# A change to a kernel

A Trainium2 kernel in raw Bass. Each change is traced through the code before it is run; then its result is given, and at the end why.

## The inputs

From the reference program:

~~~python
kernel_name = 'mk_lm_tower_d1_tok_ids512_r4_9efc51'
~~~

The reference program's inputs, by name, type and shape:

~~~text
x: int32 [32, 128]
itok_BS_0_21: int32 [32, 128]
L0_tok_W_embed: float32 [22, 128]
L0_tok_W_proj: float32 [128, 128]
L0_tok_b_proj: float32 [128]
L0_tok_W_gap: float32 [256]
L0_tok_b_gap: float32 [1]
L0_attn_Wq: float32 [8, 16]
L0_attn_Wk: float32 [8, 16]
L0_attn_Wv: float32 [8, 16, 16]
L0_attn_Wm: float32 [128, 128]
L0_ffn_Wg: float32 [128, 8]
L0_ffn_W: float32 [8, 128, 512]
L0_ffn_V: float32 [8, 128, 512]
L0_ffn_W2: float32 [8, 512, 128]
~~~

## The kernel

This version passes the check below. Parts that the changes do not touch are left out, as marked.

~~~python
import concourse.bass as bass
from concourse import mybir
from contextlib import ExitStack
def tower(nc, tok_x, tok_y, we_t, w_proj, b_proj, w_gap, b_gap, iota66, wqk_pl, wv_bd, w_m, w_g, w_up, v_up, w_down,
          eye, below, head_mask, row_consts, rank8, region0, out):
    f32 = mybir.dt.float32
    i32 = mybir.dt.int32
    ALU = mybir.AluOpType
    ACT = mybir.ActivationFunctionType
    AX = mybir.AxisListType
    NB, T, E = 32, 128, 128
    NV = we_t.shape[1]
    H = T // 2
    ROWS = 26
# ... lines 15 to 29 left out
    with ctx:
        def sb(name, shape, dt=f32):
            return ctx.enter_context(nc.sbuf_tensor(name, shape, dt))
        def pb(name, shape, dt=f32):
            return ctx.enter_context(nc.psum_tensor(name, shape, dt))
        def sem(name):
            return ctx.enter_context(nc.semaphore(name))
        th_dram = nc.dram_tensor("th_dram", (2, NB, T, T), f32).ap()
        g_dram = nc.dram_tensor("g_dram", (2, NB, T, T), f32).ap()
        x_dram = nc.dram_tensor("x_dram", (2, NB, T, T), f32).ap()
        REG = NB * T + 128
        NX, F = 8, 512
        FC = F // 128
        NH, HD = 8, 16
        NQ = NB // 4
        TILES = 2 * NB * T // 128 + NX - 1
# ... lines 46 to 52 stand in the diff
        xd_dram = nc.dram_tensor("xd_dram", (NX * REG + 128, ROW), f32).ap()
        y_dram = nc.dram_tensor("y_dram", (2 * NB * T, E), f32).ap()
        fr, bf16 = mybir.dt.float32r, mybir.dt.bfloat16
        V3 = 3 * NV
        wet_sb = sb("wet_sb", [E, NV])
        wproj_sb = sb("wproj_sb", [E, E])
        bproj_sb = sb("bproj_sb", [E, 1])
        wgap_sb = sb("wgap_sb", [E, 2])
        bgap_sb = sb("bgap_sb", [128, 1])
# ... lines 62 to 67 stand in the diff
        h1 = thf
        wqk_sb = sb("wqk_sb", [E, 32])
        wm_sb = sb("wm_sb", [E, E])
        wg_sb = sb("wg_sb", [E, NX])
        eye_sb = sb("eye_sb", [128, 128])
        below_sb = sb("below_sb", [128, 128], bf16)
        ones_sb = sb("ones_sb", [128, 128], bf16)
        mask_sb = sb("mask_sb", [128, NH])
# ... lines 76 to 78 left out
        run = sb("run", [128, NB + 1, NX])
        tokf = sb("tokf", [128, 2, NB])
# ... lines 81 to 83 left out
        ps = pb("ps", [128, 8, 512])
# ... lines 85 to 88 left out
        at, parts = 0, []
        for shape in ((2, 2, H), (2, H), (RT, H + 1), (RT, H + 1), (STEPS, H), (RING, H), (ROWS, 3, H)):
# ... lines 91 to 93 left out
            part = D[:, at:at + size]
            at += size
# ... lines 96 to 98 left out
        free = D[:, at - (RING + 3 * ROWS) * H:at]
        tokx = TH[0:V3, SKEW:SKEW + NB * T // H, :].rearrange("p a c -> p (a c)").bitcast(i32)
        toky = free[0:NV, 0:NB * T].bitcast(i32)
        gy = free[0:V3, 0:NB * T // 2].bitcast(bf16)
        ohx, ohy = (free[0:n, NB * T * k // 2:NB * T * (k + 1) // 2].bitcast(bf16) for k, n in ((2, V3), (3, NV)))
# ... lines 104 to 113 left out
        tokid = al("tokid", [128, 2, NB], i32)
# ... lines 115 to 120 left out
        cnt = al("cnt", [NV, 2, 4, NB])
        thr = al("thr", [T, NB, T])
# ... lines 123 to 131 left out
        h0q = [sb(f"h0q{k}", [T, 4, T]) for k in range(2)]
        gb = sb("gb", [T, 4, T])
        xf = sb("xf", [T, 4, T])
        xb = sb("xb", [T, 4, T])
        stage = [sb(f"stage{k}", [128, F]) for k in range(2)]
# ... lines 137 to 144 stand in the diff
        qk_hi = sb("qk_hi", [128, 128], fr)
        qk_x = sb("qk_x", [128, 128])
# ... lines 147 to 153 stand in the diff
        r1 = sb("r1", [128, 2, 2, 4])
        var = sb("var", [128, 2, 2, 4])
# ... lines 156 to 162 stand in the diff
        ohk = sb("ohk", [128, 2, 4, NX])
        msk = sb("msk", [128, 4, NX], bf16)
        top = sb("top", [128, 2, 4])
        first = sb("first", [128, 4])
        gate = sb("gate", [128, 2, 4])
        ranks = sb("ranks", [128, 2 * 4 * NX])
        rank = sb("rank", [128, 4, NX])
        slotf = sb("slotf", [128, 2, 4])
        slot = sb("slot", [128, NQ, 2, 4], i32)
        tilesf = sb("tilesf", [128, TILES])
        tilf = sb("tilf", [128, 2, TILES])
# ... lines 174 to 180 stand in the diff
        hid = [sq[1][:, F * k:F * k + F] for k in range(2)]
        hidt = xnt
        dest = sb("dest", [128, 4], i32)
        rowgate = sb("rowgate", [128, 4])
        ya = [sq[q // 2][:, 512 * (q % 2):512 * (q % 2) + 512].rearrange("p (b j) -> p b j", j=T)
              for q in range(NQ - 2)] + [t[:, :, :] for t in x1]
        yb = [t.rearrange("p (b j) -> p b j", j=T) if len(t.shape) == 2 else t for t in
              [pt[0][:, 0:512], pt[0][:, 512:1024], pt[1][:, 0:512], pt[1][:, 512:1024],
# ... lines 189 to 231 left out
        s_const = sem("s_const")
        s_consts = sem("s_consts")
        s_ldq = [sem(f"s_ldq{q}") for q in range(NQ)]
        s_half = sem("s_half")
        s_h0 = sem("s_h0")
        s_ldx = [sem(f"s_ldx{q}") for q in range(NQ)]
# ... lines 238 to 244 left out
        s_xnt = sem("s_xnt")
# ... lines 246 to 248 left out
        s_d = sem("s_d")
        s_sq = sem("s_sq")
        s_mn = sem("s_mn")
        s_p = sem("s_p")
        s_ptp = sem("s_ptp")
# ... lines 254 to 262 stand in the diff
        s_x3c = sem("s_x3c")
        s_x3tp = sem("s_x3tp")
        s_x3t = sem("s_x3t")
        s_lgp = sem("s_lgp")
        s_df = sem("s_df")
# ... lines 268 to 288 left out
        s_yl = [sem(f"s_yl{q}") for q in range(NQ)]
# ... lines 290 to 292 left out
        def need(eng, s, n):
            if n > 0:
                eng.wait_ge(s, n)
        def shifted(t, row, rows, second):
            a = t[:, row:row + rows, 0:H]
            return bass.AP(tensor=a.tensor, offset=a.offset, ap=[a.ap[0], [H + 1, rows], [1, second], [1, H]])
# ... lines 299 to 311 left out
        def weights_of(s):
            bank = 1 + s % 6
            return ps[:, bank, 0:3 * H].rearrange("p (a c) -> p a c", c=H)
        def beside(a, b):
            return bass.AP(tensor=a.tensor, offset=a.offset,
                           ap=[a.ap[0], [b.offset - a.offset, 2]] + [list(x) for x in a.ap[1:]])
# ... lines 318 to 334 left out
        def pair(piece, n, ahead):
            if 0 <= n + ahead < NB:
                piece(n + ahead)
        def quad(piece, n, ahead):
            if (n + ahead) % 4 == 0 and 0 <= n + ahead < NB:
                piece((n + ahead) // 4)
# ... lines 341 to 344 left out
        def at_tile(k):
            return slice(k, k + 1) if isinstance(k, int) else bass.ds(k, 1)
# ... lines 347 to 351 left out
        def _(sp):
            sp.dma_start(toky[:], tok_y.partition_broadcast(NV)).then_inc(s_tok, 16)
            sp.dma_start(tokx[:], tok_x.partition_broadcast(V3)).then_inc(s_tokx, 16)
            sp.wait_ge(s_thf, NQ)
            sp.wait_ge(s_thr, NQ)
# ... lines 357 to 369 left out
            def store_rows(c, first, end):
                for h in range(2):
# ... lines 372 to 375 left out
                    at = slot_of(c, lo - c * ROWS + 1)
                    for d in range(2):
                        lanes = slice(64 * h + 32 * d, 64 * h + 32 * d + 32)
                        gauge = M[lanes, at:at + hi - lo, 1:H + 1] if d else N[lanes, lo % RING:lo % RING + hi - lo, :]
                        sp.dma_start(lane_rows(g_dram, d, h, lo, hi), gauge).then_inc(s_lst[c], 16)
                        sp.dma_start(lane_rows(x_dram, d, h, lo, hi),
                                     X[lanes, at:at + hi - lo, 1:H + 1]).then_inc(s_lst[c], 16)
# ... lines 383 to 391 left out
            def load_gauge(q):
                need(sp, s_hx, q - 1)
                need(sp, s_e2, q)
# ... lines 395 to 397 left out
            def load_linear(q):
                need(sp, s_h0, q)
# ... lines 400 to 402 left out
            def load_weights(c):
                kind, e = c // NX, c % NX
                need(sp, s_whi, c - 1)
                need(sp, s_wlo, c - 1)
# ... lines 407 to 409 left out
            for n in STEPS_OF_ATTENTION:
                quad(load_linear, n, 14)
                quad(load_gauge, n, 17)
# ... lines 413 to 420 left out
            def pads():
                sp.wait_ge(s_counts, 1)
                for e in range(NX):
                    row = sp.value_load(tili[0:1, 2, e:e + 1], min_val=0, max_val=NX * REG)
                    sp.dma_start(xd_dram[bass.ds(row, 128), :], padt[:]).then_inc(s_padw, 16)
# ... lines 426 to 429 left out
            def load(k, c):
                row = sp.value_load(tili[0:1, 0, bass.ds(k, 1)] if not isinstance(k, int) else tili[0:1, 0, k:k + 1],
# ... lines 432 to 435 left out
                sp.dma_start(xrow[c], xd_dram[bass.ds(row, 128), :]).then_inc(s_xr[c], 16)
            rows_sent(HALF // 4, 1)
            for k in range(UNROLLED):
                if k == PADS_AT:
                    pads()
                if k == EARLY:
                    rows_sent(NQ, 2)
# ... lines 443 to 451 left out
            for q in range(NQ):
# ... lines 453 to 456 left out
            for q in range(NQ):
# ... lines 458 to 460 left out
            sp.wait_ge(s_out, 16 * NQ)
        @block.tensor
        def _(pe):
            def three(dst, a, b, first=True, last=True):
                nc.tensor.matmul(dst, a[0], b[0], start=first, stop=False)
                nc.tensor.matmul(dst, a[0], b[1], start=False, stop=False)
                return nc.tensor.matmul(dst, a[1], b[0], start=False, stop=last)
# ... lines 468 to 474 left out
            for q in range(NQ):
# ... lines 476 to 478 left out
            for q in range(NQ):
# ... lines 480 to 488 left out
            pe.wait_ge(s_const, 16 * 10)
# ... lines 490 to 497 left out
            nc.tensor.matmul(ps[:, 0, 0:NB], ones_f[64:96, :], zdiag[64:96, :], start=True, stop=True).then_inc(s_zp, 1)
            def turn_tokens(q):
                pe.wait_ge(s_xn, q + 1)
                need(pe, s_x3t, q - 4)
                for k in range(4):
                    m = nc.tensor.transpose(ps[:, 0, T * k:T * k + T], xn[q % 2][:, k, :], eye_sb[:])
                m.then_inc(s_xntp, 1)
            def project(q):
                r = q % 2
                pe.wait_ge(s_xnt, q + 1)
                need(pe, s_msk, q - 4)
# ... lines 509 to 512 left out
            def distances(n):
# ... lines 514 to 516 left out
                need(pe, s_sq, n)
                need(pe, s_mn, n)
# ... lines 519 to 522 left out
            def turn_and_attend(n):
                turned = n - 1
                q, k = turned // 4, turned % 4
                if n < NB:
                    pe.wait_ge(s_p, n + 1)
                    need(pe, s_pta, pta(n))
                    need(pe, s_ptd, ptd(n))
                if n > 0:
# ... lines 531 to 566 stand in the diff
                m.then_inc(s_x3tp, 1)
            def gate_logits(q):
                pe.wait_ge(s_x3t, q + 1)
                pe.wait_ge(s_qk, min(q + 5, NQ))
                need(pe, s_msk, q)
                for k in range(4):
                    m = nc.tensor.matmul(ps[:, 2, 256 + NX * k:256 + NX * k + NX], x3t[:, T * k:T * k + T], wg_sb[:],
                                         start=True, stop=True)
# ... lines 575 to 581 stand in the diff
                                 start=True, stop=True).then_inc(s_rkp, 1)
            def column(k, c):
                pe.wait_ge(s_xr[c], round_of(k, c))
                if not (isinstance(k, int) and k < 1):
                    pe.wait_ge(s_xc, k)
                    pe.wait_ge(s_xcl, k)
                nc.tensor.transpose(ps[:, 6, 0:T], xrow[c][:, 0:E], eye_sb[:]).then_inc(s_xcp, 1)
            def up(k, c, e):
                pe.wait_ge(s_xc, k + 1)
                pe.wait_ge(s_xcl, k + 1)
                for n, hi, lo, free in ((3, wup_hi, wup_lo, s_silu), (4, vup_hi, vup_lo, s_hid)):
                    if not (isinstance(k, int) and k < 1):
                        pe.wait_ge(free, k)
                    m = three(ps[:, n, :], (xcol_hi[c % 2], xcol_lo[c % 2]),
                              [w[:, bass.ds(e, 1), :].rearrange("p e f -> p (e f)") for w in (hi, lo)])
                    m.then_inc(s_up, 1)
            def turn(k, c):
# ... lines 599 to 601 left out
                for n in range(FC):
                    m = nc.tensor.transpose(ps[:, 5, T * n:T * n + T], hid[c % 2][:, T * n:T * n + T],
                                            eye_sb[:])
                m.then_inc(s_htp, 1)
            def down(k, c, e):
# ... lines 607 to 609 left out
                for n in range(FC):
                    m = nc.tensor.matmul(ps[:, 7, 0:E], hidt[c % 2][:, T * n:T * n + T],
                                         wdn[:, bass.ds(e, 1), n, :].rearrange("p e n -> p (e n)"),
                                         start=(n == 0), stop=(n == FC - 1))
                m.then_inc(s_dn, 1)
            def experts_begin():
                pe.wait_ge(s_whi, CHUNKS)
                pe.wait_ge(s_wlo, CHUNKS)
                pe.wait_ge(s_wd, 16 * NX)
# ... lines 619 to 625 stand in the diff
            def pe_tiles(first, count):
                places = range(count)
                expert = {0: expert_of(first)}
                for n in places:
                    k, c = first + n, n % 4
# ... lines 631 to 635 left out
                        expert[n - 2] = expert_of(k - 2)
                    if not isinstance(k, int) or 1 <= k < TILES + 1:
                        turn(k - 1, (c + 3) % 4)
                    if n + 1 < count and (not isinstance(k, int) or k + 1 < TILES):
                        expert[n + 1] = expert_of(k + 1)
# ... lines 641 to 659 stand in the diff
                k = n - START
                if 0 <= k < UNROLLED:
                    expert[k] = expert_of(k)
                    up(k, k % 4, expert[k])
                    column(k + 1, (k + 1) % 4)
# ... lines 665 to 673 left out
        def _(act):
# ... lines 675 to 677 left out
            for dst, src in ((wqk_sb[:], wqk_pl), (raw_v[:], wv_bd), (raw_m[:], w_m),
                             (wg_sb[:], w_g), (eye_sb[:], eye), (raw_below[:], below), (mask_sb[:], head_mask),
                             (rowc_sb[:], row_consts), (rank8_sb[:], rank8), (region_sb[:], region0)):
                act.dma_start(dst, src).then_inc(s_const, 16)
            nc.scalar.preload_act_table_set("natural_log_exp_and_others")
            for q in range(8):
                act.wait_ge(s_gyp, q + 1)
                nc.scalar.activation(gy[:, 512 * q:512 * q + 512], ps[0:V3, q, :], ACT.Copy, scale=-1.0).then_inc(s_gy, 1)
            for q in range(8):
                act.wait_ge(s_thp, q + 1)
                nc.scalar.activation(thf[:, 4 * q:4 * q + 4, :],
                                     ps[:, q, :].rearrange("p (b j) -> p b j", j=T), ACT.Copy).then_inc(s_thf, 1)
            act.wait_ge(s_const, 16 * 10)
            nc.scalar.activation(below_sb[:], raw_below[:], ACT.Copy)
            act.wait_ge(s_small, 3)
            nc.scalar.activation(wm_sb[:], ps[:, 1, 0:E], ACT.Copy).then_inc(s_wraw, 1)
# ... lines 694 to 701 left out
            def edge(dst, src):
                nc.scalar.activation(dst, src, ACT.Copy).then_inc(s_edge, 1)
# ... lines 704 to 741 left out
            def root_second(q):
                rounds[0] += 1
                root(rounds[0], 1, 1)
            def tokens_high(q):
                act.wait_ge(s_xntp, q + 1)
                need(act, s_qkp, q - 1)
                nc.scalar.activation(xnt[q % 2][:], ps[:, 0, :], ACT.Copy).then_inc(s_xnt, 1)
# ... lines 749 to 755 stand in the diff
                need(act, s_qk, q)
                nc.scalar.activation(qk_hi[:], ps[:, 2, 0:T], ACT.Copy).then_inc(s_qkh, 1)
            def square(n):
                act.wait_ge(s_mn, n + 1)
                need(act, s_ptp, n - 2)
                nc.scalar.activation(sq[n % 3][:], ps[:, 3:5, :].rearrange("p a n -> p (a n)"),
                                     ACT.Square).then_inc(s_sq, 1)
            def exponentials(n):
                act.wait_ge(s_sq, n + 1)
                for h in range(NH):
                    v = sq[n % 3][:, T * h:T * h + T]
                    m = nc.scalar.activation(v, v, ACT.Exp, bias=mn[:, n % 3, h:h + 1], scale=-1.0 / HD ** 0.5)
                m.then_inc(s_p, 1)
            def turned(n):
                act.wait_ge(s_ptp, n + 1)
                need(act, s_o, n - 1)
# ... lines 772 to 781 stand in the diff
                nc.scalar.activation(pay[q % 2][:, :, 1, 0:E], pay[q % 2][:, :, 0, 0:E], ACT.Copy).then_inc(s_x3c, 1)
            def inputs(q):
                act.wait_ge(s_x3tp, q + 1)
                need(act, s_lgp, q)
                nc.scalar.activation(x3t[:], ps[:, 0, :], ACT.Copy).then_inc(s_x3t, 1)
            def gates(q):
                act.wait_ge(s_df, q + 1)
                nc.scalar.activation(gate[:, 1, :], gate[:, 0, :], ACT.Exp).then_inc(s_ex, 1)
            def weights_high(c):
                hi, _, staged = parts_of(c)
                act.wait_ge(s_stage[c % 2], 16 * (c // 2 + 1))
                nc.scalar.activation(hi, staged, ACT.Copy).then_inc(s_whi, 1)
            def columns(k, c):
# ... lines 795 to 797 left out
                nc.scalar.activation(xcol_hi[c % 2], ps[:, 6, 0:T], ACT.Copy).then_inc(s_xc, 1)
# ... lines 799 to 803 left out
            def hidden_turned(k, c):
# ... lines 805 to 807 left out
                nc.scalar.activation(hidt[c % 2][:], ps[:, 5, :], ACT.Copy).then_inc(s_ht, 1)
            def act_tile(k, c, head=False, tail=0):
                if tail < 2:
                    silu(k, c)
                if tail < 1:
                    columns(k + 1, (c + 1) % 4)
# ... lines 814 to 822 stand in the diff
                quad(qk_high, n, 5)
# ... lines 824 to 832 stand in the diff
                    columns(0, 0)
                k = n - START
                if 0 <= k < UNROLLED:
                    act_tile(k, k % 4, head=True)
            with act.Fori(UNROLLED, ROUNDS_END, 4) as t:
# ... lines 838 to 842 left out
        def _(pool):
            pool.memset(padt[:], 0.0).then_inc(s_pad0, 1)
            pool.wait_ge(s_pad0, 1)
            pool.memset(padt[:, E:E + 1], float(2 * NB * T)).then_inc(s_pad0, 1)
            pool.iota(tili[:, 3, 0:TILES], [[1, TILES]], base=0, channel_multiplier=0)
            pool.memset(ones_sb[:], 1.0).then_inc(s_consts, 1)
            pool.iota(tokid[:], [[NB * T, 2], [T, NB]], base=0, channel_multiplier=1).then_inc(s_consts, 1)
# ... lines 850 to 857 stand in the diff
            pool.wait_ge(s_init, 2)
            pool.memset(M[64:128, 0, 1:H + 1], 0.0)
            pool.memset(TH[64:128, 0, :], 0.0)
            pool.memset(TH[64:128, 1, :], -NEG).then_inc(s_init, 1)
            for i in range(BLKS):
                for k in range(ROWS):
                    s, at = i * ROWS + k, slot_of(i, k)
                    n = N[:, s % RING, :]
                    pool.wait_ge(s_add, i * ADDS + k + 1)
                    pool.tensor_tensor(C3[:, k, 0:2, :], shifted(M, at, 1, 2),
                                       bass.AP(tensor=n.tensor, offset=n.offset,
                                               ap=[n.ap[0], [H, 1], [0, 2], [1, H]]),
                                       ALU.subtract).then_inc(s_diff, 1)
                    pool.tensor_tensor(C3[:, k, 2, :], M[:, at + 1, 0:H], n, ALU.subtract).then_inc(s_diff, 1)
# ... lines 872 to 878 stand in the diff
                pool.wait_ge(s_pay, q + 1)
                for k in pairs:
                    for j in range(2):
                        pool.indirect_dma_start(xd_dram, bass.IndirectOffsetOnAxis(slot[:, q, j, k:k + 1], 0),
                                                pay[q % 2][:, k, j, :], None).then_inc(s_sc[2 * k + j], 16)
            def send_two(q):
                send(q, (0, 1))
            def send_others(q):
                send(q, (2, 3))
            def sent(q):
                if q + 2 >= NQ:
# ... lines 890 to 893 left out
            def scatter(k, c):
                pool.wait_ge(s_dest, k + 1)
                pool.wait_ge(s_y, k + 1)
                pool.nop(nofuse=True)
# ... lines 898 to 906 stand in the diff
            for k in range(UNROLLED - 3, UNROLLED):
                scatter(k, k % 4)
            with pool.Fori(UNROLLED, ROUNDS_END, 4) as t:
                for c in range(4):
# ... lines 911 to 914 left out
        def _(dve):
            chain = [0]
            def link(ins):
                chain[0] += 1
                ins.then_inc(s_dv, 1)
                dve.wait_ge(s_dv, chain[0])
# ... lines 921 to 948 left out
            link(V_.tensor_scalar(bgap2[:], bgap_sb[:], -2.0, None, ALU.mult))
            dve.wait_ge(s_small, 3)
            V_.tensor_scalar(n2a[:], ps[:, 0, 0:1], -2.0 / T, bgap2[:, 0:1], ALU.mult, ALU.add).then_inc(s_gap, 1)
            dve.wait_ge(s_consts, 2)
            V_.tensor_copy(tokf[:], tokid[:])
            V_.tensor_copy(run[:, 0, :], region_sb[:]).then_inc(s_consts, 1)
            dve.wait_ge(s_gap, 1)
            dve.wait_ge(s_init, 3)
            dve.wait_ge(s_consts, 3)
            def row(t, s):
                return cells(t, s, 1, H + 1)
            for i in range(BLKS):
                def best_from_above(k):
                    at = slot_of(i, k)
                    need(dve, s_row, i * ROWS + k)
                    if k == 0:
                        need(dve, s_ren, 4 * i)
                    nc.vector.scalar_tensor_tensor(above(k), cells(M, at, 0, H), n2a[:, 0:1], row(M, at),
                                                   ALU.add, ALU.max).then_inc(s_above, 1)
                def weigh(k):
                    at = slot_of(i, k)
                    need(dve, s_lin, i * ROWS + k)
                    dve.wait_ge(s_coef, 2 * (i * ROWS + k + 1))
                    if k == 0:
                        need(dve, s_ren, 4 * i)
                    x = shifted(X, at, 1, 2)
                    x = bass.AP(tensor=x.tensor, offset=x.offset, ap=[x.ap[0], x.ap[2], x.ap[3]])
                    nc.vector.tensor_tensor(U[:, k % 2], x, weights_of(i * ROWS + k)[:, 0:2, :], ALU.mult).then_inc(s_weigh, 1)
                def best_of_row(k):
                    s, at = i * ROWS + k, slot_of(i, k + 1)
# ... lines 979 to 983 left out
                    nc.vector.tensor_tensor_scan(row(M, at), above(k), TH[:, s, :], cells(M, at, 0, 1),
# ... lines 985 to 1001 left out
                def sum_of_row(k):
                    at = slot_of(i, k + 1)
# ... lines 1004 to 1006 left out
                    nc.vector.tensor_tensor_scan(row(X, at), weights_of(i * ROWS + k)[:, 2, :], V[:, k % 2, :], cells(X, at, 0, 1),
                                                 ALU.mult, ALU.add).then_inc(s_lin, 1)
# ... lines 1009 to 1019 left out
                if i < BLKS - 1:
                    def from_row(t, r):
                        a = t[:, slot_of(i, ROWS) + r, :]
                        return bass.AP(tensor=a.tensor, offset=a.offset, ap=[a.ap[0], [1, H + 2]])
# ... lines 1024 to 1028 left out
                    nc.vector.tensor_scalar(te[:], ye[:], -float(X0_BITS), LN2 / ONE, ALU.add, ALU.mult).then_inc(s_ren, 1)
# ... lines 1030 to 1041 left out
            link(V_.tensor_scalar(tz[ends, :], yz[ends, :], -float(X0_BITS), LN2 / ONE, ALU.add, ALU.mult))
# ... lines 1043 to 1045 left out
            V_.scalar_tensor_tensor(zdiag[ends, :],
                                    bass.AP(tensor=total.tensor, offset=total.offset, ap=[total.ap[0], [0, NB]]),
                                    mz[ends, 0:1], eye_sb[ends, ends], ALU.add, ALU.mult).then_inc(s_zd, 1)
            def over(a, n):
                return bass.AP(tensor=a.tensor, offset=a.offset, ap=[a.ap[0], a.ap[1], [0, n]])
            def each(a, n):
                return bass.AP(tensor=a.tensor, offset=a.offset, ap=[a.ap[0], [0, n], a.ap[1]])
            dve.wait_ge(s_zp, 1)
            link(V_.tensor_scalar(nvt[:], ps[:, 0, 0:NB], -1.0, 2.0 * LNX0, ALU.mult, ALU.add))
# ... lines 1055 to 1061 left out
            def posterior(q):
# ... lines 1063 to 1065 left out
                link(V_.tensor_tensor(xf[:], xf[:], h[:], ALU.mult))
                link(V_.tensor_tensor(xf[:], xf[:], xb[:, :, ::-1], ALU.mult))
                link(V_.tensor_tensor(h[:], xf[:], h[:], ALU.mult))
                dve.engine_nop().then_inc(s_h0, 1)
            def moments(c, src):
# ... lines 1071 to 1077 left out
                if c == 0:
                    link(m)
                    m = V_.scalar_tensor_tensor(var[:, 0, 1, :], var[:, 0, 0, :], EPS, mv[:, 0, :, 1], ALU.mult, ALU.add)
                m.then_inc(s_var, 1)
            rounds = [0]
            def inverse_roots(c, n):
# ... lines 1084 to 1086 left out
                link(V_.tensor_tensor(t, r, r, ALU.mult))
                link(V_.tensor_tensor(t, t, y, ALU.mult))
                link(V_.tensor_scalar(t, t, -0.5, 1.5, ALU.mult, ALU.add))
                link(V_.tensor_tensor(r, r, t, ALU.mult))
# ... lines 1091 to 1093 left out
            def first_norms(q):
                h = h0q[q % 2]
                inverse_roots(0, 2)
                for k in range(4):
                    m = V_.tensor_scalar(x1[q % 2][:, k, :], h[:, k, :], mv[:, 0, k, 0:1], r1[:, 0, 0, k:k + 1],
                                         ALU.subtract, ALU.mult)
                link(m)
                need(dve, s_va, q - 1)
                need(dve, s_xntp, q - 1)
                for k in range(4):
                    m = V_.tensor_scalar(xn[q % 2][:, k, :], h[:, k, :], mv[:, 0, k, 0:1], r1[:, 0, 1, k:k + 1],
                                         ALU.subtract, ALU.mult)
                m.then_inc(s_xn, 1)
                V_.tensor_tensor(h1[:, 4 * q:4 * q + 4, :], h[:], x1[q % 2][:], ALU.add).then_inc(s_hx, 1)
            def queries_keys(q):
                dve.wait_ge(s_qkh, q + 1)
                need(dve, s_d, 4 * q - 4)
                link(V_.scalar_tensor_tensor(qk_x[:], qk_hi[:].bitcast(f32), rowc_sb[:, 0:1], ps[:, 2, 0:T],
                                             ALU.mult, ALU.add))
                V_.tensor_scalar(qs[q % 2][:], qk_x[:], rowc_sb[:, 1:2], rowc_sb[:, 2:3], ALU.mult, ALU.add)
                link(V_.tensor_scalar(qk_k[:], qk_x[:], rowc_sb[:, 3:4], rowc_sb[:, 4:5], ALU.mult, ALU.add))
                V_.tensor_tensor(kx[q % 2][:].rearrange("p (h s) -> p h s", s=T), each(qk_k[:], NH),
                                 over(mask_sb[:], T), ALU.mult).then_inc(s_qk, 1)
# ... lines 1117 to 1139 stand in the diff
                V_.tensor_tensor(h1[:, b, :], h1[:, b, :], ps[:, 1, :].rearrange("p (b j) -> p b j", j=T),
                                 ALU.add).then_inc(s_h1, 1)
                dve.wait_ge(s_h1, q + 1)
                moments(1, lambda k: h1[:, 4 * q + k, :])
            def second_norms(q):
                inverse_roots(1, 1)
                need(dve, s_sent, q - 1)
                for k in range(4):
                    m = V_.tensor_scalar(pay[q % 2][:, k, 0, 0:E], h1[:, 4 * q + k, :], mv[:, 1, k, 0:1], r1[:, 1, 0, k:k + 1],
                                         ALU.subtract, ALU.mult)
                m.then_inc(s_x3, 1)
            def pick(src, k):
                link(V_.tensor_reduce(top[:, k, :], src, AX.X, ALU.max))
                link(V_.tensor_tensor(eq[:], src, over(top[:, k, :], NX), ALU.is_equal))
                link(V_.tensor_tensor(eq[:], eq[:], each(rank8_sb[:], 4), ALU.mult))
                link(V_.tensor_reduce(first[:], eq[:], AX.X, ALU.max))
                link(V_.tensor_tensor(ohk[:, k], each(rank8_sb[:], 4), over(first[:], NX), ALU.is_equal))
            def choose(q):
# ... lines 1158 to 1160 left out
                link(V_.scalar_tensor_tensor(lg2[:], ohk[:, 0], -1e30, lg[:], ALU.mult, ALU.add))
# ... lines 1162 to 1164 left out
            def read_ranks(q):
                dve.wait_ge(s_rkp, q + 1)
                V_.tensor_copy(ranks[:], ps[:, 0, 0:64]).then_inc(s_rkc, 1)
            def places(q):
                dve.wait_ge(s_rkc, q + 1)
                for k in range(4):
                    link(V_.tensor_tensor(run[:, 4 * q + k + 1, :], run[:, 4 * q + k, :],
                                          ranks[:, 32 + NX * k:40 + NX * k], ALU.add))
                link(V_.tensor_tensor(rank[:], run[:, 4 * q:4 * q + 4, :],
                                      ranks[:, 0:32].rearrange("p (b e) -> p b e", e=NX), ALU.add))
                V_.tensor_tensor(ohk[:, 0], ohk[:, 0], rank[:], ALU.mult)
                link(V_.tensor_tensor(ohk[:, 1], ohk[:, 1], rank[:], ALU.mult))
# ... lines 1177 to 1180 left out
                link(V_.reciprocal(top[:, 0, :], gate[:, 0, :]))
                link(V_.tensor_tensor(top[:, 1, :], top[:, 0, :], gate[:, 1, :], ALU.mult))
# ... lines 1183 to 1191 left out
            def list_tiles(first, count, gap):
                at = slice(0, count)
                link(V_.tensor_tensor_scan(ends, ones8[:], tiles, 0.0, ALU.mult, ALU.add))
                link(V_.tensor_tensor(past[:, at, :], over(tilesf[:, at], NX), each(ends, count), ALU.is_ge))
                link(V_.tensor_reduce(tilf[:, 0, at], past[:, at, 0:NX - 1], AX.X, ALU.add))
                link(V_.tensor_tensor(past[:, at, :], past[:, at, :], each(gap, count), ALU.mult))
                link(V_.tensor_reduce(tilf[:, 1, at], past[:, at, :], AX.X, ALU.add))
                V_.tensor_copy(tili[:, 1, first:first + count], tilf[:, 0, at])
            def early_tiles():
                link(V_.memset(ones8[:], 1.0))
                link(V_.tensor_copy(tilesf[:], tili[:, 3, 0:TILES]))
                link(V_.tensor_tensor(counts, run[:, HALF, :], region_sb[:], ALU.subtract))
# ... lines 1204 to 1206 left out
                link(V_.tensor_scalar(jump, tiles, -1.0, float(REG // 128), ALU.mult, ALU.add))
                list_tiles(0, EARLY, jump)
                at = slice(0, EARLY)
                link(V_.tensor_tensor(tilf[:, 1, at], tilf[:, 1, at], tilesf[:, at], ALU.add))
                V_.tensor_scalar(tili[:, 0, at], tilf[:, 1, at], 128.0, None, ALU.mult).then_inc(s_table, 1)
                link(V_.tensor_tensor(starts, ends, tiles, ALU.subtract))
                link(V_.tensor_scalar(starts, starts, -1.0, float(EARLY), ALU.mult, ALU.add))
                link(V_.scalar_tensor_tensor(done, starts, 0.0, tiles, ALU.max, ALU.min))
            def other_tiles():
                V_.tensor_copy(tili[:, 2, 0:NX], run[:, NB, :]).then_inc(s_counts, 1)
                link(V_.tensor_tensor(counts, run[:, NB, :], region_sb[:], ALU.subtract))
# ... lines 1218 to 1221 left out
                link(V_.tensor_scalar(jump, tiles, -1.0, float(REG // 128), ALU.mult, ALU.add))
# ... lines 1223 to 1225 left out
                at = slice(0, TILES - EARLY)
                link(V_.scalar_tensor_tensor(tilf[:, 1, at], tilf[:, 1, at], done[:, 0:1], tilesf[:, at], ALU.add, ALU.add))
                V_.tensor_scalar(tili[:, 0, EARLY:TILES], tilf[:, 1, at], 128.0, float(NX * REG),
                                 ALU.mult, ALU.min).then_inc(s_table, 1)
            def hidden(k, c):
# ... lines 1231 to 1234 left out
                V_.tensor_tensor(hid[c % 2], act_up[c % 2], ps[:, 4, :], ALU.mult).then_inc(s_hid, 1)
# ... lines 1236 to 1247 left out
            def gated(k, c):
# ... lines 1249 to 1251 left out
                V_.tensor_scalar(yrow[c], ps[:, 7, 0:E], rowgate[:, c:c + 1], None, ALU.mult).then_inc(s_y, 1)
            def dve_tile(k, c, head=False, tail=0):
                if tail < 2:
                    hidden(k, c)
                if tail < 1:
                    column_low(k + 1, (c + 1) % 4)
                if tail < 2:
                    destination(k, c)
# ... lines 1260 to 1283 stand in the diff
                k = n - START
                if 0 <= k < UNROLLED:
                    dve_tile(k, k % 4, head=True)
            with dve.Fori(UNROLLED, ROUNDS_END, 4) as t:
                for c in range(4):
# ... lines 1289 to 1291 left out
            for q in range(NQ):
# ... lines 1293 to 1297 left out
def kernel(**inputs):
# ... lines 1299 to 1303 left out
    x = np.asarray(inputs["x"])
    y = np.asarray(inputs["itok_BS_0_21"])
    laid = {
        "tok_x": x.reshape(-1), "tok_y": y.reshape(-1),
        "we_t": np.asarray(inputs["L0_tok_W_embed"]).T,
        "w_proj": np.asarray(inputs["L0_tok_W_proj"]),
        "b_proj": np.asarray(inputs["L0_tok_b_proj"]).reshape(-1, 1),
        "w_gap": np.asarray(inputs["L0_tok_W_gap"]).reshape(2, 128).T,
        "b_gap": np.broadcast_to(np.asarray(inputs["L0_tok_b_gap"]).reshape(1, 1), (128, 1)),
        "iota66": (np.arange(66, dtype=np.float32) % 22).reshape(66, 1),
    }
    wq, wk, wv = (np.asarray(inputs["L0_attn_W" + c]) for c in "qkv")
    NH, HD = wq.shape
    wqk_pl = np.zeros((128, 32), wq.dtype)
    wv_bd = np.zeros((128, 128), wv.dtype)
    for h in range(NH):
        r = slice(HD * h, HD * h + HD)
        for part in range(2):
            wqk_pl[r, NH * part + h] = wq[h]
            wqk_pl[r, NH * (2 + part) + h] = wk[h]
# ... lines 1324 to 1326 left out
    part = p % 32 // NH
    q_or_k = part // 2
    laid.update({
        "wqk_pl": wqk_pl, "wv_bd": wv_bd,
        "w_m": np.asarray(inputs["L0_attn_Wm"]), "w_g": np.asarray(inputs["L0_ffn_Wg"]),
        "w_up": np.asarray(inputs["L0_ffn_W"]), "v_up": np.asarray(inputs["L0_ffn_V"]),
        "w_down": np.asarray(inputs["L0_ffn_W2"]),
        "eye": np.eye(128, dtype=f), "below": (p[:, None] < p[None, :]).astype(f),
        "head_mask": (p[:, None] % NH == np.arange(NH)).astype(f),
# ... lines 1336 to 1348 left out
~~~

## The check

Each version is built for the chip and then run in the instruction-level simulator with its race detector on. The run must end, and the outputs must be finite and agree with the reference within bounds. A version can fail by a data race, a semaphore race, a deadlock, NaN or inf, wrong values, a read of memory that it has not written, or a refusal by the build. The simulator fills memory that was never written with NaN and refuses most reads of bytes that still belong to an earlier tile.

## Change 1, to the kernel above

~~~diff
--- before.py
+++ after.py
@@ -46,7 +46,7 @@
         HALF = NB // 2
         EARLY = 2 * HALF * T // 128 - NX + 1
         START, UNROLLED = NB + 1, 28
-        TABLE_AT, PADS_AT = HALF + 13, 19
+        TABLE_AT, PADS_AT = HALF + 12, 19
         ROUNDS_END = UNROLLED + (TILES - UNROLLED) // 8 * 8
         ROW = E + 2
         EPS = 1e-5
@@ -62,6 +62,7 @@
         iota_sb = sb("iota_sb", [V3, 1])
         n2a = sb("n2a", [128, 1])
         nvt = sb("nvt", [128, NB])
+        spread_sb = sb("spread_sb", [128, 8, 2 * HD])
         zdiag = sb("zdiag", [128, NB])
         ones_f = sb("ones_f", [128, 128])
         thf = sb("thf", [T, NB, T])
@@ -137,8 +138,10 @@
         x1 = [sb(f"x1{k}", [T, 4, T]) for k in range(2)]
         xn = [sb(f"xn{k}", [T, 4, T]) for k in range(2)]
         xnt = [sb(f"xnt{k}", [128, 512]) for k in range(2)]
-        on = [sb(f"on{k}", [T, 4, T]) for k in range(2)]
-        ont = sb("ont", [128, 512])
+        rden = sb("rden", [128, T])
+        heads_sb = sb("heads_sb", [128, 4, T])
+        ybuf = sb("ybuf", [T, 4, T])
+        ont = [sb(f"ont{k}", [128, 512]) for k in range(2)]
         x3t = sb("x3t", [128, 512])
         sq = [sb(f"sq{k}", [128, 1024]) for k in range(3)]
         pt = [sb(f"pt{k}", [128, 1024]) for k in range(2)]
@@ -147,7 +150,7 @@
         qk_k = sb("qk_k", [128, 128])
         qs = [sb(f"qs{k}", [128, 128], fr) for k in range(2)]
         kx = [sb(f"kx{k}", [128, 1024], fr) for k in range(2)]
-        va = [sb(f"va{k}", [128, 4, NH, HD + 1]) for k in range(2)]
+        va = [sb(f"va{k}", [128, 4, NH, 2 * HD]) for k in range(2)]
         pay = [sb(f"pay{k}", [128, 4, 2, ROW]) for k in range(2)]
         st6 = sb("st6", [128, 4, 6])
         mv = sb("mv", [128, 2, 4, 2])
@@ -156,7 +159,7 @@
         lnv = sb("lnv", [128, 2, 2, 4])
         nwt = sb("nwt", [128, 2, 4])
         mn = sb("mn", [128, 3, NH])
-        rc = sb("rc", [128, 2, NH])
+        rc = sb("rc", [128, NH])
         lg = sb("lg", [128, 4, NX])
         lg2 = sb("lg2", [128, 4, NX])
         eq = sb("eq", [128, 4, NX])
@@ -174,7 +177,7 @@
         past = sb("past", [128, TILES, NX])
         ones8 = sb("ones8", [128, NX])
         xrow = [stage[k // 2][:, ROW * (k % 2):ROW * (k % 2) + ROW] for k in range(4)]
-        yrow = [on[k // 4][:, k % 4, :] for k in range(4)]
+        yrow = [ybuf[:, k, :] for k in range(4)]
         xcol_hi = [sb(f"xcol_hi{k}", [128, T], fr)[:, :] for k in range(2)]
         xcol_lo = [sb(f"xcol_lo{k}", [128, T], fr)[:, :] for k in range(2)]
         act_up = [sq[0][:, F * k:F * k + F] for k in range(2)]
@@ -254,9 +257,10 @@
         s_pta = sem("s_pta")
         s_ptd = sem("s_ptd")
         s_o = sem("s_o")
+        s_num = sem("s_num")
+        s_rden = sem("s_rden")
+        s_bc = sem("s_bc")
         s_on = sem("s_on")
-        s_ontp = sem("s_ontp")
-        s_ont = sem("s_ont")
         s_rp = sem("s_rp")
         s_h1 = sem("s_h1")
         s_x3 = sem("s_x3")
@@ -531,36 +535,41 @@
                     need(pe, s_pta, pta(n))
                     need(pe, s_ptd, ptd(n))
                     pe.wait_ge(s_va, q + 1)
-                    need(pe, s_on, turned)
-                for h in range(NH):
-                    if n < NB:
+                    if k == 0:
+                        need(pe, s_num, 2 * q)
+                        need(pe, s_rden, q)
+                    if k == 3:
+                        need(pe, s_h1, q)
+                if n < NB:
+                    for h in range(NH):
                         last = nc.tensor.transpose(ps[:, 5 + h // 4, T * (h % 4):T * (h % 4) + T],
                                                    sq[n % 3][:, T * h:T * h + T], eye_sb[:])
-                        if h == NH - 1:
-                            last.then_inc(s_ptp, 1)
-                    if n > 0:
-                        m = nc.tensor.matmul(ps[:, 7, (HD + 1) * h:(HD + 1) * (h + 1)],
-                                             pt[turned % 2][:, T * h:T * h + T], va[q % 2][:, k, h, :],
-                                             start=True, stop=True)
-                        if h == NH - 1:
-                            m.then_inc(s_o, 1)
-            def turn_heads(q):
-                pe.wait_ge(s_on, 4 * q + 4)
-                pe.wait_ge(s_xnt, min(q + 4, NQ))
-                need(pe, s_x3t, q - 1)
+                    last.then_inc(s_ptp, 1)
+                if n > 0:
+                    for h in [*range(0, NH, 2), *range(1, NH, 2)]:
+                        bank, at = (1, 0) if k == 3 else (7, T * k)
+                        nc.tensor.matmul(ps[16 * (h - h % 2):16 * (h - h % 2) + 32, bank, at:at + T],
+                                         va[q % 2][:, k, h, :], pt[turned % 2][:, T * h:T * h + T],
+                                         start=(k in (0, 3) and h % 2 == 0), stop=(k == 3 and h % 2 == 1))
+                    for h in [*range(0, NH, 2), *range(1, NH, 2)]:
+                        m = nc.tensor.matmul(ps[16 * (h - h % 2):16 * (h - h % 2) + 32, 7, 3 * T:4 * T],
+                                             spread_sb[:, 2 * k + h % 2, :], pt[turned % 2][:, T * h:T * h + T],
+                                             start=False, stop=(k == 3 and h % 2 == 1))
+                    m.then_inc(s_o, 1)
+            def spread(q):
+                pe.wait_ge(s_rden, q + 1)
+                pe.wait_ge(s_num, 2 * q + 2)
                 for k in range(4):
-                    m = nc.tensor.transpose(ps[:, 0, T * k:T * k + T], on[q % 2][:, k, :], eye_sb[:])
-                m.then_inc(s_ontp, 1)
+                    m = nc.tensor.matmul(ps[:, 1, T * k:T * k + T], heads_sb[:, k, :], rden[:], start=True, stop=True)
+                m.then_inc(s_bc, 1)
             def merge(q):
-                pe.wait_ge(s_ont, q + 1)
-                need(pe, s_h1, q)
+                pe.wait_ge(s_on, q + 1)
                 for k in range(4):
                     c = slice(T * k, T * k + T)
-                    m = nc.tensor.matmul(ps[:, 1, c], ont[:, c], wm_sb[:], start=True, stop=True)
+                    m = nc.tensor.matmul(ps[:, 1, c], ont[q % 2][:, c], wm_sb[:], start=True, stop=True)
                 m.then_inc(s_rp, 1)
             def turn_inputs(q):
                 pe.wait_ge(s_x3, q + 1)
-                pe.wait_ge(s_ont, min(q + 2, NQ))
                 need(pe, s_rkc, q)
                 for k in range(4):
                     m = nc.tensor.transpose(ps[:, 0, T * k:T * k + T], pay[q % 2][:, k, 0, 0:E], eye_sb[:])
@@ -575,7 +584,7 @@
                 m.then_inc(s_lgp, 1)
             def ranks(q):
                 pe.wait_ge(s_msk, q + 1)
-                pe.wait_ge(s_ont, min(q + 3, NQ))
+                pe.wait_ge(s_xnt, min(q + 6, NQ))
                 nc.tensor.matmul(ps[:, 0, 0:32], below_sb[:], msk[:, :, :].rearrange("p b e -> p (b e)"),
                                  start=True, stop=True)
                 nc.tensor.matmul(ps[:, 0, 32:64], ones_sb[:], msk[:, :, :].rearrange("p b e -> p (b e)"),
@@ -619,7 +628,8 @@
                 pe.wait_ge(s_table, 1)
                 pe.wait_ge(s_sq, NB)
                 pe.wait_ge(s_mn, NB)
-                pe.wait_ge(s_on, NB)
+                pe.wait_ge(s_num, 2 * NQ)
+                pe.wait_ge(s_rden, NQ)
             expert = {}
             def expert_of(k):
                 return pe.value_load(tili[0:1, 1, at_tile(k)], min_val=0, max_val=NX - 1)
@@ -641,19 +651,19 @@
                     if not isinstance(k, int) or k >= 2:
                         down(k - 2, (c + 2) % 4, expert[n - 2])
             pe.wait_ge(s_const, 16 * 10)
-            pe.wait_ge(s_consts, 5)
+            pe.wait_ge(s_consts, 6)
             pe.wait_ge(s_wraw, 1)
             for n in STEPS_OF_ATTENTION:
                 pair(distances, n, 2)
                 if 0 <= n <= NB:
                     turn_and_attend(n)
                 quad(turn_tokens, n, 8)
-                quad(gate_logits, n, -12)
-                quad(turn_heads, n, -5)
-                quad(ranks, n, -14)
+                quad(gate_logits, n, -11)
+                quad(spread, n, -5)
+                quad(ranks, n, -13)
                 quad(project, n, 6)
-                quad(turn_inputs, n, -11)
-                quad(merge, n, -7)
+                quad(turn_inputs, n, -10)
+                quad(merge, n, -6)
                 if n == START - 1:
                     experts_begin()
                     column(0, 0)
@@ -749,7 +759,11 @@
             def values(q):
                 need(act, s_o, 4 * q - 4)
                 act.wait_ge(s_xn, q + 1)
-                nc.scalar.activation(va[q % 2][:, :, :, 0:HD], xn[q % 2][:].rearrange("p b (h d) -> p b h d", d=HD),
+                act.wait_ge(s_consts, 5)
+                v = va[q % 2][:]
+                nc.scalar.activation(bass.AP(tensor=v.tensor, offset=v.offset,
+                                             ap=[v.ap[0], [4 * HD, 2 * NH], [3 * HD, 2], [1, HD]]),
+                                     xn[q % 2][:].rearrange("p b (c j d) -> p (b c) j d", j=2, d=HD),
                                      ACT.Copy).then_inc(s_va, 1)
             def qk_high(q):
                 act.wait_ge(s_qkp, q + 1)
@@ -772,10 +786,11 @@
                 nc.scalar.activation(pt[n % 2][:, 0:512], ps[:, 5, :], ACT.Copy).then_inc(s_pta, 1)
                 if n % 2 == 0:
                     nc.scalar.activation(pt[n % 2][:, 512:1024], ps[:, 6, :], ACT.Copy).then_inc(s_pta, 1)
-            def heads_high(q):
-                act.wait_ge(s_ontp, q + 1)
-                need(act, s_rp, q)
-                nc.scalar.activation(ont[:], ps[:, 0, :], ACT.Copy).then_inc(s_ont, 1)
+            def numerators(q):
+                act.wait_ge(s_o, 4 * q + 4)
+                need(act, s_rp, q - 1)
+                nc.scalar.activation(ont[q % 2][:, 0:3 * T], ps[:, 7, 0:3 * T], ACT.Copy).then_inc(s_num, 1)
+                nc.scalar.activation(ont[q % 2][:, 3 * T:4 * T], ps[:, 1, 0:T], ACT.Copy).then_inc(s_num, 1)
             def copy_inputs(q):
                 act.wait_ge(s_x3, q + 1)
                 need(act, s_sent, q - 1)
@@ -814,9 +829,8 @@
                 if not (head and k < 1) and tail < 3:
                     hidden_turned(k - 1, (c + 3) % 4)
             for n in STEPS_OF_ATTENTION:
-                quad(heads_high, n, -6)
                 quad(tokens_high, n, 7)
-                quad(inputs, n, -12)
+                quad(inputs, n, -11)
                 pair(exponentials, n, 1)
                 quad(posterior, n, 12)
                 quad(root_first, n, 10)
@@ -824,9 +838,10 @@
                 quad(values, n, 2)
                 pair(square, n, 2)
                 pair(turned, n, 0)
-                quad(root_second, n, -9)
-                quad(copy_inputs, n, -11)
-                quad(gates, n, -14)
+                quad(numerators, n, -4)
+                quad(root_second, n, -8)
+                quad(copy_inputs, n, -10)
+                quad(gates, n, -13)
                 if 0 <= n + 1 < CHUNKS:
                     weights_high(n + 1)
                 if n == START - 1:
@@ -850,8 +865,11 @@
             pool.memset(M[:, :, 0:1], NEG)
             pool.memset(X[:, :, 0:1], X0)
             pool.memset(X[:, 0, 1:H + 1], X0)
+            pool.memset(spread_sb[:], 0.0)
             pool.memset(ones_f[:], 1.0).then_inc(s_init, 1)
             pool.wait_ge(s_init, 1)
+            for j in range(8):
+                pool.memset(spread_sb[:, j, j::8], 1.0)
             pool.memset(M[0:64, 0, 1:H + 1], NEG)
             pool.memset(M[0:64, 0, 0:1], 0.0)
             pool.memset(TH[0:64, T:STEPS, :], 0.0).then_inc(s_init, 1)
@@ -872,7 +890,13 @@
             for c in range(BLKS):
                 pool.wait_ge(s_lst[c], stored[c])
             for r in range(2):
-                pool.memset(va[r][:, :, :, HD:HD + 1], 1.0).then_inc(s_consts, 1)
+                pool.memset(va[r][:], 0.0).then_inc(s_consts, 1)
+            pool.wait_ge(s_const, 16 * 10)
+            for k in range(4):
+                eye = eye_sb[:, 2 * k:2 * k + 1]
+                of_heads = bass.AP(tensor=eye.tensor, offset=eye.offset, ap=[eye.ap[0], [32, 4], [1, 2], [0, HD]])
+                m = pool.tensor_copy(heads_sb[:, k, :].rearrange("p (c j d) -> p c j d", j=2, d=HD), of_heads)
+            m.then_inc(s_consts, 1)
             def send(q, pairs):
                 pool.wait_ge(s_slot, q + 1)
                 pool.wait_ge(s_x3c, q + 1)
@@ -898,9 +922,9 @@
                 pool.indirect_dma_start(y_dram, bass.IndirectOffsetOnAxis(dest[:, c:c + 1], 0), yrow[c], None,
                                         bounds_check=2 * NB * T - 1, oob_is_err=False).then_inc(s_ys[c], 16)
             for n in STEPS_OF_ATTENTION:
-                quad(sent, n, -18)
-                quad(send_two, n, -16)
-                quad(send_others, n, -17)
+                quad(sent, n, -17)
+                quad(send_two, n, -15)
+                quad(send_others, n, -16)
                 k = n - START - 3
                 if k >= 0:
                     scatter(k, k % 4)
@@ -1117,23 +1141,23 @@
             def nearest(n):
                 dve.wait_ge(s_d, n + 1)
                 need(dve, s_p, n - 2)
-                link(V_.tensor_reduce(rc[:, 0, :], ps[:, 3:5, :].rearrange("p a (h s) -> p (a h) s", s=T),
+                link(V_.tensor_reduce(rc[:], ps[:, 3:5, :].rearrange("p a (h s) -> p (a h) s", s=T),
                                       AX.X, ALU.min, apply_absolute_value=True))
-                V_.scalar_tensor_tensor(mn[:, n % 3, :], rc[:, 0, :], 1.0 / HD ** 0.5, rc[:, 0, :],
+                V_.scalar_tensor_tensor(mn[:, n % 3, :], rc[:], 1.0 / HD ** 0.5, rc[:],
                                         ALU.mult, ALU.mult).then_inc(s_mn, 1)
             def turned(n):
                 if n % 2:
                     dve.wait_ge(s_ptp, n + 1)
                     need(dve, s_o, n - 1)
                     V_.tensor_copy(pt[n % 2][:, 512:1024], ps[:, 6, :]).then_inc(s_ptd, 1)
-            def normalise(n):
-                q, k = n // 4, n % 4
-                dve.wait_ge(s_o, n + 1)
-                need(dve, s_ontp, q - 1)
-                o = ps[:, 7, 0:NH * (HD + 1)].rearrange("p (h d) -> p h d", d=HD + 1)
-                link(V_.reciprocal(rc[:, 1, :], o[:, :, HD]))
-                V_.tensor_tensor(on[q % 2][:, k, :].rearrange("p (h d) -> p h d", d=HD), o[:, :, 0:HD],
-                                 over(rc[:, 1, :], HD), ALU.mult).then_inc(s_on, 1)
+            def denominators(q):
+                dve.wait_ge(s_o, 4 * q + 4)
+                need(dve, s_bc, q)
+                V_.reciprocal(rden[:], ps[:, 7, 3 * T:4 * T]).then_inc(s_rden, 1)
+            def normalise(q):
+                dve.wait_ge(s_bc, q + 1)
+                dve.wait_ge(s_num, 2 * q + 2)
+                V_.tensor_tensor(ont[q % 2][:], ont[q % 2][:], ps[:, 1, :], ALU.mult).then_inc(s_on, 1)
             def residual(q):
                 dve.wait_ge(s_rp, q + 1)
                 b = slice(4 * q, 4 * q + 4)
@@ -1260,24 +1284,25 @@
                 if not (head and k < 2):
                     gated(k - 2, (c + 2) % 4)
             for n in STEPS_OF_ATTENTION:
-                quad(read_ranks, n, -15)
+                quad(read_ranks, n, -14)
                 pair(nearest, n, 2)
+                quad(normalise, n, -5)
                 quad(queries_keys, n, 4)
-                quad(residual, n, -8)
+                quad(residual, n, -7)
                 quad(posterior, n, 11)
                 quad(first_moments, n, 11)
                 pair(turned, n, 0)
-                quad(second_norms, n, -10)
+                quad(second_norms, n, -9)
                 quad(first_norms, n, 9)
-                pair(normalise, n, -1)
-                quad(choose, n, -13)
-                quad(places, n, -15)
+                quad(denominators, n, -4)
+                quad(choose, n, -12)
+                quad(places, n, -14)
                 quad(log_posterior, n, 13)
                 if 0 <= n < CHUNKS:
                     weights_low(n)
                 if n == TABLE_AT:
                     early_tiles()
-                if n == NB + 12:
+                if n == NB + 11:
                     other_tiles()
                 if n == START - 1:
                     column_low(0, 0)
~~~

### Trace

1. Hunks in order.
 - `TABLE_AT` goes from HALF+13 to HALF+12 (29 to 28).
 - `spread_sb` is new, [128, 8, 32]. `on` goes; `rden`, `heads_sb`, `ybuf` and a doubled `ont` come. `va` grows to 32 columns a head, `rc` loses a dimension, and `yrow` moves to `ybuf`.
 - Semaphores `s_num`, `s_rden`, `s_bc` are added; `s_ontp`, `s_ont` are removed.
 - PE: attention writes transposed heads into bank 7 (k=0..2) and bank 1 (k=3), with denominators in bank 7 columns 384:512. `spread` replaces `turn_heads`; `merge`, `turn_inputs`, `ranks` and `experts_begin` have new waits.
 - PE schedule: `gate_logits` -12 to -11, `ranks` -14 to -13, `turn_inputs` -11 to -10, `merge` -7 to -6.
 - ACT: `values` writes a strided `va`, `numerators` replaces `heads_high`, and late pieces move one step earlier.
 - Pool: memsets for `spread_sb` and `va`, copies for `heads_sb`, sends one step earlier.
 - DVE: `denominators` and a per-quad `normalise`; late pieces one step earlier, `queries_keys` stays at +4.

2. Layout of `va`. The strides are [64, 16], [48, 2], [1, 16]. An even head fills columns 0:16 of its 32, and an odd head starts at 48 = 32+16, so it fills 16:32. The other columns are zero from `pool.memset(va[r][:], 0.0)`, counted in `s_consts`. The existing increments are 1, 1, 1, then two memsets, giving 5, which is what `values` waits for. The heads copy gives 6, which PE waits for. This agrees.

3. Accumulation bits. For k=0, even heads use start=True at partitions 0, 32, 64, 96 of bank 7, one quadrant each, and clear the whole bank there. Odd heads add in columns 0:128. The denominators at 384:512 use start=False: bits are clear, so the first overwrites and the rest add. For k=1 and 2, new columns have clear bits, so the even head overwrites and the odd adds. For k=3, bank 1 is opened afresh by the even heads. By the Trainium skill's PSUM page, first_mm clears bank × quadrant, so no live group loses its bits before another add: the k=0 evens all precede the odds. Sound.

4. Denominator indices. `spread_sb[:, j, j::8] = 1` gives rows j, j+8, j+16, j+24 of each quadrant, with j = 2k + h%2. After k=3 all 128 rows are positive sums, so the reciprocal is finite. `heads_sb[:, k]` picks eye columns 32c+2k+j, thus row 32c+2k+j goes to the 16 partitions of head 2c+j. Values are right. `spread_sb` is zeroed before `s_init` 1, which Pool waits for before writing the ones. They precede the `s_init` 2 increment in program order, and the later `s_consts` wait of PE is on Pool increments long afterwards.

5. Does bank 1 survive its sharing? For q=0: the k=3 write is at PE step 4, `numerators(0)` at ACT step 4, `spread(0)` at PE step 5 after `s_num` 2 and `s_rden` 1, `merge(0)` at step 6 after `s_on` 1, `residual(0)` at DVE step 7. The next k=3 write is at PE step 8 after `need(pe, s_h1, 1)`. Ordered.

6. Bank 7 reads. `numerators(q)` reads columns 0:384 on ACT, `denominators(q)` reads 384:512 on DVE, and both wait only for `s_o` 4q+4 besides older counts. Nothing orders the two reads of the same bank and quadrants. The Trainium skill's PSUM page says that ScalarE-read against VectorE-read collides too. Whether the checker's race detector counts a pair of reads is not shown. This stays a possible fault.

7. The moved pieces need their waits rechecked against the schedule. `gate_logits(q)` has unchanged waits: `pe.wait_ge(s_x3t, q + 1)`, `pe.wait_ge(s_qk, min(q + 5, NQ))`. It now runs at n = 4q+11, so `gate_logits(0)` is at PE step 11 and waits for `s_x3t` 1 and `s_qk` 5.
 `s_x3t` 1 comes from `inputs(0)` at ACT step 11, which needs `turn_inputs(0)` at PE step 10, which needs `second_norms(0)` at DVE step 9. That part is reachable.

8. Who raises `s_qk` to 5? Only `queries_keys` increments it among the printed lines, once a call, so the fifth is `queries_keys(4)`. `quad(queries_keys, n, 4)` runs it where n+4 = 16, at DVE step 12. In that step DVE first issues `quad(read_ranks, n, -14)` (12-14 is not a multiple of 4, skipped) and then `pair(nearest, n, 2)`, which is `nearest(14)`: `dve.wait_ge(s_d, n + 1)`, thus `s_d` 15.

9. Who raises `s_d` to 15? `distances(14)`, by `pair(distances, n, 2)` at PE step 12. The increment line is left out, but the count pairs with `nearest(n)` waiting for n+1, one increment a step. At PE step 11 the last issued is `distances(13)`, giving 14. The PE queue then stands at `gate_logits(0)` in step 11 and cannot issue step 12.

10. The cycle: PE step 11 waits for `s_qk` 5; that needs DVE to pass `nearest(14)`; that needs `distances(14)`, behind the blocked wait on PE. Is `min(q + 5, NQ)` a way out? For q=0 it is 5 with NQ=8, so no. In the old schedule `gate_logits(0)` was at PE step 12, after `distances(14)`, and the same wait could be met. The one-step move is what closes the cycle.

11. The other moved waits. `ranks(0)` at step 13 waits `s_xnt` 6: `tokens_high(5)` is at ACT step 13, from `turn_tokens(5)` at PE step 12; reachable on its own. `ranks` must also follow `choose(0)` at DVE step 12. `project(5)` at step 14 waits `s_msk` 1, also fine. None of them opens the cycle.

12. Space grows by about 7 KiB net; the total cannot be formed from the printed lines.

13. Weighing: the PE/DVE cycle at step 11/12 holds on every schedule, since both queues issue in program order. The unordered pair of reads in bank 7 occurs earlier, but depends on how the detector treats two reads. The forecast is that the run stops with PE waiting for `s_qk` and DVE for `s_d`.

Verdict before the run: it deadlocks (chance of passing: 4 in 100).

### Result

The version failed with a data race.

~~~text
PsumBankConflict: PSUM bank conflict (core 0): DVE READ(ps) and the earlier Activation READ(ps) both use PSUM bank 7, partitions 0-31, and nothing orders them: the earlier instruction is Activation instruction #539 and engine DVE is only synchronized with Activation instructions through #525.
Prior Instruction I-6431 : ACT Activation wait:S[s_o]>=4 out=[dt.float32@ont0_set:[[512, 128], [1, 384]]] in=[dt.float32@ps_set+3584:[[4096, 128], [1, 384]], 0, 1, 0] func=ActivationFunctionType.Copy  update:S[s_num]++1
Current Instruction I-10562 : DVE Reciprocal wait:S[s_o]>=4 out=[dt.float32@rden_set:[[128, 128], [1, 128]]] in=[dt.float32@ps_set+3968:[[4096, 128], [1, 128]]]  update:S[s_rden]++1
~~~

## Trying a fix

Step 6 found it: `numerators(0)` (ACT #539) and `denominators(0)` share only `s_o` 4, while DVE knows ACT through #525. A wait on `s_num` orders DVE last. Steps 7 to 10 also hold, so `gate_logits` returns to -12, behind `distances(14)`.

~~~diff
--- before.py
+++ after.py
@@ -659,5 +659,5 @@
                     turn_and_attend(n)
                 quad(turn_tokens, n, 8)
-                quad(gate_logits, n, -11)
+                quad(gate_logits, n, -12)
                 quad(spread, n, -5)
                 quad(ranks, n, -13)
@@ -1153,4 +1153,5 @@
             def denominators(q):
                 dve.wait_ge(s_o, 4 * q + 4)
+                dve.wait_ge(s_num, 2 * q + 2)
                 need(dve, s_bc, q)
                 V_.reciprocal(rden[:], ps[:, 7, 3 * T:4 * T]).then_inc(s_rden, 1)
~~~

`s_num` 2q+2 follows both ACT copies, and they never wait for `s_rden` q+1, so the bank 7 reads gain an order without a cycle. At PE step 12 `distances(14)` precedes `gate_logits(0)`; DVE issues `queries_keys(4)` before `choose(0)`, so `s_qk` 5 and then `s_lgp` are reachable. The risk is a hidden wait in the left-out parts of `choose` or the ACT pieces, or another bank conflict past step 4. Passing is more likely than not. Chance of passing: 77 in 100.

The patched version passed the check.

The run confirms both edits together; neither was tested alone, so the cycle was never seen in a run, and the patched version was not run on a chip. The patch cures the conflict, giving up the overlap of the reciprocal with ScalarE's two copies and the earlier step of `gate_logits`. Its count is one more than needed: `s_num` 2q+1 already follows the bank 7 copy, and `denominators` does not read bank 1.

## Why change 1 failed

The deciding rule is in the message and in the Trainium skill's page on PSUM: two engines may not touch one bank and quadrant at once, reads against reads included, and disjoint columns do not help.

Before the change `normalise` on VectorE alone read bank 7 during attention, while ScalarE took the turned heads from bank 0.

A chip can be harmed too, when the two reads overlap in time: the page measures `PSUM_COLLISION` and wrong data for overlapping ScalarE and VectorE reads.

The trace in hindsight. Step 6 found the exact pair, then left it as "a possible fault" because "Whether the checker's race detector counts a pair of reads is not shown". The check lists a data race as a failure, and the skill page that the step cites counts read against read. Step 13 then ranked the pair below the cycle, although the missing order is met at step 4, well before step 11. Step 1 also misreads one hunk: it gives `turn_inputs` a new wait, while the diff only removes its wait on `s_ont`.

The cycle of steps 7 to 10 recounts correctly on the printed lines, with the increment of `s_d` taken from a left-out line. It was not run, since the conflict ended the simulation first. The patched version does not have it: `gate_logits` is back at -12, after `distances(14)`, while `ranks` and `turn_inputs` keep their earlier steps.

To carry over. When an accumulator bank is evacuated by two engines that wait on the same matmul semaphore, check for an order between the two reads themselves wherever they share a quadrant of the bank, even at disjoint columns. Rank such a missing order by the step at which it is met.
